# A change to a kernel

A Trainium2 kernel in Tile. Each change is traced through the code before it is run; then its result is given, and at the end why.

## The inputs

From the reference program:

~~~python
kernel_name = 'mk_seq_postln_d2_jaxref_r8_89d953'
~~~

The reference program's inputs, by name, type and shape:

~~~text
L0_attn_x: float32 [32, 256, 128]
L0_attn_w_qkv: float32 [384, 128]
L0_attn_w_out: float32 [128, 128]
L0_attn_b_out: float32 [128]
L0_ffn_W_fc: float32 [512, 128]
L0_ffn_ln_w: float32 [512]
L0_ffn_ln_b: float32 [512]
L0_ffn_W_proj: float32 [128, 512]
L1_attn_ln_g: float32 [128]
L1_attn_ln_b: float32 [128]
L1_attn_W_kv: float32 [128, 256]
L1_attn_W_x: float32 [16, 16]
L1_attn_W_xa: float32 [16, 16]
L1_attn_W_out: float32 [128, 128]
L1_ffn_w_gate: int32 [384, 128]
L1_ffn_w_up: int32 [384, 128]
L1_ffn_w_down: int32 [128, 384]
~~~

## The kernel

This version passes the check below.

~~~python
import math
from contextlib import ExitStack
import concourse.bass as bass
import concourse.tile as tile
from concourse import mybir
from concourse.masks import make_identity
from concourse._compat import with_exitstack
F32 = mybir.dt.float32
F32R = mybir.dt.float32r
I32 = mybir.dt.int32
AF = mybir.ActivationFunctionType
ALU = mybir.AluOpType
AX = mybir.AxisListType
PSUM = bass.MemoryType.PSUM
P = 128
D = 128
H = 16
S = 256
NB = 32
GB = 2
NG = NB // GB
GW = 2
NQK = 3
GT = GW * GB
TOK = GT * P
HID0 = 512
HID1 = 384
NC0 = HID0 // P
NC1 = HID1 // P
SCALE = 1.0 / 127.0
LN_EPS = 1e-5
VW = 129
@with_exitstack
def fused_kernel(
    ctx: ExitStack,
    tc: tile.TileContext,
    x,
    w_qkvT,
    w_outT,
    b_out,
    cos_t,
    sin_t,
    w_fcT,
    ln_w0,
    ln_b0,
    w_projT,
    ln_g1,
    ln_b1,
    w_kv,
    w_xT,
    w_out1,
    w_gateT,
    w_upT,
    w_downT,
    out,
):
    nc = tc.nc
    xv = x.rearrange("(g b p t) d -> g p b t d", g=NG, b=GB, p=P)
    ov = out.rearrange("(g b p t) d -> g p b t d", g=NG, b=GB, p=P)
    const = ctx.enter_context(tc.tile_pool(name="const", bufs=1))
    xpool = ctx.enter_context(tc.tile_pool(name="xpool", bufs=1))
    psA = ctx.enter_context(tc.tile_pool(name="psA", bufs=2, space=PSUM))
    psB = ctx.enter_context(tc.tile_pool(name="psB", bufs=2, space=PSUM))
    psC = ctx.enter_context(tc.tile_pool(name="psC", bufs=2, space=PSUM))
    psM = ctx.enter_context(tc.tile_pool(name="psM", bufs=2, space=PSUM))
    wk = ctx.enter_context(tc.tile_pool(name="wk", bufs=2))
    ep = ctx.enter_context(tc.tile_pool(name="ep", bufs=6))
    qkp = ctx.enter_context(tc.tile_pool(name="qkp", bufs=3))
    sm = ctx.enter_context(tc.tile_pool(name="sm", bufs=4))
    X = {}
    def load_x(g):
        X[g] = xpool.tile([P, GT, D], F32, tag="X", name=f"X{g}", bufs=7)
        nc.sync.dma_start(X[g].rearrange("p (b t) d -> p b t d", b=GB), xv[g])
    def cload(name, ap, shape, dt=F32, tag=None):
        t = const.tile(shape, dt, name=name) if tag is None else wk.tile(shape, dt, tag=tag, name=name)
        nc.sync.dma_start(t, ap)
        return t
    load_x(0)
    ident = const.tile([P, P], F32, name="ident")
    make_identity(nc, ident)
    wqkv = cload("wqkv", w_qkvT, [P, 3 * D])
    cosT = cload("cosT", cos_t, [P, 2 * D])
    sinT = cload("sinT", sin_t, [P, 2 * D])
    wout0 = cload("wout0", w_outT, [P, D])
    bout = cload("bout", b_out.rearrange("(o d) -> o d", o=1).broadcast_to([P, D]), [P, D])
    wfc_raw = cload("wfc_raw", w_fcT, [P, HID0], tag="t1")
    wpj_raw = cload("wpj_raw", w_projT.rearrange("(c p) d -> p c d", p=P), [P, NC0, D], tag="t2")
    lnw = cload("lnw", ln_w0.rearrange("(c p) -> p c", p=P), [P, NC0])
    lnb = cload("lnb", ln_b0.rearrange("(c p) -> p c", p=P), [P, NC0])
    lng1 = cload("lng1", ln_g1.rearrange("(p o) -> p o", o=1), [P, 1])
    lnb1 = cload("lnb1", ln_b1.rearrange("(p o) -> p o", o=1), [P, 1])
    wkv = cload("wkv", w_kv, [P, 2 * D])
    wx = cload("wx", w_xT.rearrange("(o h) g -> o (h g)", o=1).broadcast_to([P, H * H]), [P, H * H])
    wout1 = cload("wout1", w_out1, [P, D])
    wg_i = cload("wg_i", w_gateT, [P, HID1], I32, tag="xhi")
    wu_i = cload("wu_i", w_upT, [P, HID1], I32, tag="xlo")
    wd_i = cload("wd_i", w_downT.rearrange("(c p) d -> p c d", p=P), [P, NC1, D], I32, tag="gt")
    ones = const.tile([P, P], F32, name="ones")
    nc.vector.memset(ones, 1.0)
    nhalf = const.tile([P, 1], F32, name="nhalf")
    nc.vector.memset(nhalf, -0.5)
    zero8 = const.tile([8, S], F32, name="zero8")
    nc.vector.memset(zero8, 0.0)
    QKB = {}
    for l in range(2):
        for i in range(NQK):
            t = const.tile([P, 2, 4, S], F32R, name=f"QK{l}_{i}")
            nc.gpsimd.memset(t.bitcast(F32), 0.0)
            nc.sync.dma_start(
                t[3:P:16, 1].bitcast(F32).rearrange("p c (x t) -> p (c x) t", t=P),
                ones[0:8].unsqueeze(1).broadcast_to([8, 8, P]),
            )
            QKB[l, i] = t
    V0 = [const.tile([P, GW, H, 32], F32, name=f"V0_{i}") for i in range(3)]
    for t in V0:
        nc.gpsimd.memset(t, 0.0)
        for c in range(4):
            nc.gpsimd.memset(t[:, :, 4 * c : 4 * c + 4, 9 * (c % 2) + 8 : 9 * (c % 2) + 9], 1.0)
    V1 = [const.tile([P, GW, 4, VW], F32, name=f"V1_{i}") for i in range(3)]
    for t in V1:
        nc.gpsimd.memset(t[:, :, :, D : D + 1], 1.0)
    def ternary(raw, n, name):
        q = const.tile([P, n], F32R, name=name)
        rs = sm.tile([P, 1], F32, name=name + "_rs")
        nc.vector.tensor_reduce(rs, raw, AX.X, ALU.add, apply_absolute_value=True)
        ps = psM.tile([P, 512], F32, tag="m", name=name + "_ps")
        nc.tensor.matmul(ps[:, 0:1], ones, rs, start=True, stop=True)
        th = sm.tile([P, 1], F32, name=name + "_th")
        nth = sm.tile([P, 1], F32, name=name + "_nth")
        cnt = float(P * n)
        nc.vector.tensor_scalar(th, ps[:, 0:1], 1.0 / cnt, 1e-6, ALU.mult, ALU.add)
        nc.vector.tensor_scalar(nth, th, -0.5, None, ALU.mult)
        nc.vector.tensor_scalar(th, th, 0.5, None, ALU.mult)
        pos = wk.tile([P, n], F32, tag="tern", name=name + "_pos", bufs=1)
        nc.vector.tensor_scalar(pos, raw, th, None, ALU.is_gt)
        nc.vector.scalar_tensor_tensor(q, raw, nth, pos, ALU.is_lt, ALU.subtract)
        nc.vector.tensor_scalar(q, q.bitcast(F32), -1.0, None, ALU.mult)
        return q
    wfc = ternary(wfc_raw, HID0, "wfc")
    wpj = ternary(wpj_raw.rearrange("p c d -> p (c d)"), HID0, "wpj").rearrange("p (c d) -> p c d", c=NC0)
    cb_ps = psM.tile([P, 512], F32, tag="m", name="cb_ps")
    for c in range(NC0):
        nc.tensor.matmul(
            cb_ps[:, 0:1], wpj[:, c, :].bitcast(F32), lnb[:, c : c + 1], start=(c == 0), stop=(c == NC0 - 1)
        )
    cb = const.tile([P, 1], F32, name="cb")
    nc.vector.tensor_copy(cb, cb_ps[:, 0:1])
    wg = const.tile([P, HID1], F32R, name="wg")
    nc.vector.tensor_copy(wg, wg_i)
    wu = const.tile([P, HID1], F32R, name="wu")
    nc.vector.tensor_copy(wu, wu_i)
    wd = const.tile([P, NC1, D], F32, name="wd")
    nc.vector.tensor_copy(wd, wd_i)
    def stats(y, n, nm):
        st = sm.tile([P, n, 6], F32, tag="st", name=f"st{nm}")
        mv = sm.tile([P, n, 2], F32, tag="mv", name=f"mv{nm}")
        for t in range(n):
            nc.vector.bn_stats(st[:, t, :], y[:, t, :])
            nc.vector.bn_aggr(mv[:, t, :], st[:, t, :])
        rstd = sm.tile([P, n], F32, tag="rstd", name=f"rstd{nm}")
        nc.gpsimd.tensor_scalar(rstd, mv[:, :, 1], LN_EPS, None, ALU.add)
        nc.gpsimd.tensor_tensor(rstd, rstd, nhalf.broadcast_to([P, n]), ALU.pow)
        return mv, rstd
    def normalise(dst, y, mv, rstd, n, eng):
        for t in range(n):
            eng.tensor_scalar(
                dst[:, t, :], y[:, t, :], mv[:, t, 0:1], rstd[:, t : t + 1], ALU.subtract, ALU.mult
            )
    def layernorm(dst, y, n, nm, eng=None):
        mv, rstd = stats(y, n, nm)
        normalise(dst, y, mv, rstd, n, eng or nc.vector)
    def psm(nm, n=TOK):
        return psM.tile([P, n], F32, tag="m", name=nm)
    def transposes(src, n, nm):
        ps = psm(f"tp{nm}", n * P)
        for t in range(n):
            nc.tensor.transpose(ps[:, t * P : (t + 1) * P], src[:, t, :], ident)
        return ps
    QK = {}
    VV = {}
    ACC = {}
    def stack(l, b, hi, lo):
        q = QKB[l, b % NQK]
        QK[l, b] = q
        nc.sync.dma_start(q[3:P:16, 0].bitcast(F32), zero8.unsqueeze(1).broadcast_to([8, 4, S]))
        for c in range(4):
            rows = slice(32 * c, 32 * c + 32)
            for w in range(2):
                for s_ in range(3):
                    src = lo if s_ == 2 - w else hi
                    nc.sync.dma_start(q[s_:P:4, w, c, :].bitcast(F32), src[w][rows].bitcast(F32))
    def prep0(b):
        nm = f"p{b}"
        x2 = X[b // GB][:, GW * (b % GB) : GW * (b % GB) + GW, :]
        pt = transposes(x2, GW, nm)
        xT = wk.tile([P, S], F32, tag="xT", name=f"xT{nm}")
        nc.scalar.copy(xT, pt)
        yield
        ps = psm(f"pqk{nm}").rearrange("p (w t d) -> p w t d", w=2, t=GW)
        for w in range(2):
            for t in range(GW):
                nc.tensor.matmul(
                    ps[:, w, t, :], xT[:, t * P : (t + 1) * P], wqkv[:, w * D : (w + 1) * D], start=True, stop=True
                )
        t1 = wk.tile([P, 2, S], F32, tag="t1", name=f"t1{nm}")
        t2 = wk.tile([P, 2, S], F32, tag="t2", name=f"t2{nm}")
        ps2 = ps.rearrange("p w t d -> p w (t d)")
        nc.vector.tensor_tensor(t1, ps2, cosT.unsqueeze(1).broadcast_to([P, 2, S]), ALU.mult)
        ps3 = ps2.rearrange("p w (h e d) -> p w h e d", e=2, d=4)
        t23 = t2.rearrange("p w (h e d) -> p w h e d", e=2, d=4)
        sn3 = sinT.rearrange("p (h e d) -> p h e d", e=2, d=4)
        for e in range(2):
            nc.vector.tensor_tensor(
                t23[:, :, :, e, :],
                ps3[:, :, :, 1 - e, :],
                sn3[:, :, e, :].unsqueeze(1).broadcast_to([P, 2, 2 * H, 4]),
                ALU.mult,
            )
        yield
        pv = psm(f"pv{nm}", S).rearrange("p (t h d) -> p t h d", h=H, d=8)
        for t in range(GW):
            nc.tensor.matmul(
                pv[:, t].rearrange("p h d -> p (h d)"),
                xT[:, t * P : (t + 1) * P],
                wqkv[:, 2 * D : 3 * D],
                start=True,
                stop=True,
            )
        v0 = V0[b % 3]
        for ci in range(2):
            nc.scalar.copy(
                v0.rearrange("p t (cp x) k -> p t cp x k", cp=2)[:, :, :, 4 * ci : 4 * ci + 4, 9 * ci : 9 * ci + 8],
                pv.rearrange("p t (cp x) d -> p t cp x d", cp=2)[:, :, :, 4 * ci : 4 * ci + 4, :],
            )
        VV[0, b] = v0
        yield
        nc.gpsimd.tensor_tensor(t1, t1, t2, ALU.add)
        yield
        pt = psm(f"qT{nm}").rearrange("p (w t) -> p w t", w=2)
        for w in range(2):
            for t in range(GW):
                nc.tensor.transpose(pt[:, w, t * P : (t + 1) * P], t1[:, w, t * P : (t + 1) * P], ident)
        hi = wk.tile([P, 2, S], F32R, tag="qhi", name=f"qhi{nm}")
        lo = wk.tile([P, 2, S], F32R, tag="qlo", name=f"qlo{nm}")
        nc.scalar.copy(hi, pt)
        nc.vector.tensor_tensor(lo, pt, hi.bitcast(F32), ALU.subtract)
        yield
        stack(0, b, [hi[:, w] for w in range(2)], [lo[:, w] for w in range(2)])
        yield
    def prep1(b):
        nm = f"r{b}"
        x2 = X[b // GB][:, GW * (b % GB) : GW * (b % GB) + GW, :]
        xn = wk.tile([P, GW, D], F32, tag="xn", name=f"xn{nm}")
        mv, rstd = stats(x2, GW, nm)
        yield
        normalise(xn, x2, mv, rstd, GW, nc.vector)
        yield
        pt = transposes(xn, GW, nm)
        hT = wk.tile([P, S], F32, tag="xT", name=f"hT{nm}")
        nc.scalar.activation(hT, pt, AF.Identity, bias=lnb1, scale=lng1)
        yield
        ps = psm(f"pq{nm}")
        nc.tensor.matmul(ps[:, 0:S], wkv[:, 0:D], hT, start=True, stop=True)
        for t in range(GW):
            nc.tensor.matmul(
                ps[:, S + t * D : S + (t + 1) * D], hT[:, t * P : (t + 1) * P], wkv[:, D : 2 * D], start=True, stop=True
            )
        hi = wk.tile([P, 2, S], F32R, tag="qhi", name=f"qhi{nm}")[:, 0]
        lo = wk.tile([P, 2, S], F32R, tag="qlo", name=f"qlo{nm}")[:, 0]
        nc.scalar.copy(hi, ps[:, 0:S])
        nc.vector.tensor_tensor(lo, ps[:, 0:S], hi.bitcast(F32), ALU.subtract)
        v = wk.tile([P, GW, D], F32, tag="v1", name=f"v{nm}", bufs=3)
        nc.scalar.copy(v.rearrange("p t d -> p (t d)"), ps[:, S : 2 * S])
        VV[1, b] = v
        yield
        stack(1, b, [hi, hi], [lo, lo])
        yield
    def maxes(l, b):
        nm = f"{l}_{b}"
        q = QK[l, b]
        M = sm.tile([P, GW, H], F32, tag="M", name=f"M{nm}")
        for c in range(4):
            for r in range(4):
                h = 4 * c + r
                rr = slice(32 * r, 32 * r + 32)
                pa = psA.tile([P, 2, S], F32, tag="a", name=f"pa{nm}_{h}")
                for it in range(2):
                    nc.tensor.matmul(
                        pa[:, it, :],
                        q[rr, 0, c, it * P : (it + 1) * P],
                        q[rr, 1, c, :],
                        start=True,
                        stop=True,
                        tile_position=(32 * r, 0),
                    )
                nc.vector.tensor_reduce(M[:, :, h], pa, AX.X, ALU.max)
                yield
        MN = sm.tile([P, GW, H, 2], F32R, tag="MN", name=f"MN{nm}")
        nc.vector.tensor_scalar(MN[:, :, :, 0], M, -1.0, None, ALU.mult)
        nc.vector.scalar_tensor_tensor(
            MN[:, :, :, 1], M, -1.0, MN[:, :, :, 0].bitcast(F32), ALU.mult, ALU.subtract
        )
        pm = psm(f"pm{nm}", S)
        for t in range(GW):
            nc.tensor.transpose(
                pm[0:32, t * P : (t + 1) * P], MN[:, t].rearrange("p h x -> p (h x)").bitcast(F32), ident
            )
        mT = sm.tile([32, S], F32R, tag="mT", name=f"mT{nm}", bufs=2)
        nc.scalar.copy(mT, pm[0:32, :])
        for c in range(4):
            nc.sync.dma_start(q[3:P:16, 0, c, :].bitcast(F32), mT[8 * c : 8 * c + 8, :].bitcast(F32))
        yield
    def expo(l, b, c, r, scale):
        q = QK[l, b]
        rr = slice(32 * r, 32 * r + 32)
        pb = psB.tile([P, 2, S], F32, tag="b", name=f"pb{l}_{b}_{c}{r}")
        for jt in range(2):
            nc.tensor.matmul(
                pb[:, jt, :],
                q[rr, 1, c, jt * P : (jt + 1) * P],
                q[rr, 0, c, :],
                start=True,
                stop=True,
                tile_position=(32 * r, 0),
            )
        e = ep.tile([P, 2, S], F32, tag=f"e{l}", name=f"e{l}_{b}_{c}{r}", bufs=10 if l == 0 else 3)
        nc.scalar.activation(e, pb, AF.Exp, scale=scale)
        return e
    def attend0(b):
        v0 = VV[0, b]
        oT = wk.tile([P, 2, S], F32, tag="oT", name=f"oT{b}")
        ACC[0, b] = oT
        es = {}
        def flush(cp):
            po = psC.tile([P, S], F32, tag="c", name=f"po{b}_{cp}")
            for ci in range(2):
                for jt in range(2):
                    for r in range(4):
                        nc.tensor.matmul(
                            po[32 * r : 32 * r + 32, :],
                            v0[:, jt, 8 * cp + 4 * ci + r, :],
                            es[2 * cp + ci, r][:, jt, :],
                            start=(ci == 0 and jt == 0),
                            stop=(ci == 1 and jt == 1),
                            tile_position=(0, 32 * r),
                        )
            nc.scalar.copy(oT[:, cp, :], po)
        for c in range(4):
            for r in range(4):
                es[c, r] = expo(0, b, c, r, 1.0 / math.sqrt(8.0))
                if r == 0 and c == 2:
                    flush(0)
                yield
        flush(1)
        yield
    def post0(b):
        nm = f"q{b}"
        oT = ACC.pop((0, b))
        x2 = X[b // GB][:, GW * (b % GB) : GW * (b % GB) + GW, :]
        xb = wk.tile([P, GW, D], F32, tag="xb", name=f"xb{nm}")
        nc.gpsimd.tensor_tensor(xb, x2, bout.unsqueeze(1).broadcast_to([P, GW, D]), ALU.add)
        otok = wk.tile([P, GW, D], F32, tag="otok", name=f"otok{nm}")
        tp = psm(f"ot{nm}").rearrange("p (a k) -> p a k", k=P)
        for it in range(2):
            for cp in range(2):
                nc.tensor.transpose(tp[:, 2 * it + cp, :], oT[:, cp, it * P : (it + 1) * P], ident)
        tpv = tp.rearrange("p a (r k) -> p a r k", k=32)
        rd = sm.tile([P, 4, 2, 4], F32, tag="rd0", name=f"rd{nm}")
        ov4 = otok.rearrange("p t (cp k) -> p (t cp) k", cp=2)
        for ci in range(2):
            nc.vector.reciprocal(rd[:, :, ci, :], tpv[:, :, :, 9 * ci + 8])
            nc.vector.tensor_tensor(
                ov4[:, :, 32 * ci : 32 * ci + 32].rearrange("p a (r d) -> p a r d", d=8),
                tpv[:, :, :, 9 * ci : 9 * ci + 8],
                rd[:, :, ci, :].unsqueeze(3).broadcast_to([P, 4, 4, 8]),
                ALU.mult,
            )
        yield
        yield from outproj(b, otok, wout0, xb, nm)
    def outproj(b, otok, w, res, nm):
        x2 = X[b // GB][:, GW * (b % GB) : GW * (b % GB) + GW, :]
        pt = transposes(otok, GW, nm + "o")
        oTT = wk.tile([P, S], F32, tag="xT", name=f"oTT{nm}")
        nc.scalar.copy(oTT, pt)
        yield
        py = psm(f"py{nm}", S).rearrange("p (t d) -> p t d", d=D)
        for t in range(GW):
            nc.tensor.matmul(py[:, t, :], oTT[:, t * P : (t + 1) * P], w, start=True, stop=True)
        y = wk.tile([P, GW, D], F32, tag="y2", name=f"y{nm}")
        nc.vector.tensor_tensor(y, py, res, ALU.add)
        yield
        mv, rstd = stats(y, GW, nm)
        yield
        normalise(x2, y, mv, rstd, GW, nc.gpsimd)
        yield
    def split_T(x4, nm):
        pt = transposes(x4, GT, nm)
        hi = wk.tile([P, TOK], F32R, tag="xhi", name=f"xhi{nm}")
        lo = wk.tile([P, TOK], F32R, tag="xlo", name=f"xlo{nm}")
        nc.scalar.copy(hi, pt)
        nc.vector.tensor_tensor(lo, pt, hi.bitcast(F32), ALU.subtract)
        return hi, lo
    def ffn0(g):
        nm = f"f{g}"
        x4 = X[g]
        hi, lo = split_T(x4, nm)
        yield
        hn = wk.tile([P, GT, HID0], F32, tag="hn", name=f"hn{nm}", bufs=1)
        for t in range(GT):
            ph = psm(f"ph{nm}_{t}", HID0)
            nc.tensor.matmul(ph, hi[:, t * P : (t + 1) * P], wfc, start=True, stop=False)
            nc.tensor.matmul(ph, lo[:, t * P : (t + 1) * P], wfc, start=False, stop=True)
            nc.scalar.activation(hn[:, t, :], ph, AF.Gelu)
        yield
        st = sm.tile([P, GT, 6], F32, tag="st", name=f"st{nm}")
        mv = sm.tile([P, GT, 2], F32, tag="mv", name=f"mv{nm}")
        for t in range(GT):
            nc.vector.bn_stats(st[:, t, :], hn[:, t, :])
            nc.vector.bn_aggr(mv[:, t, :], st[:, t, :])
            yield
        rstd = sm.tile([P, GT], F32, tag="rstd", name=f"rstd{nm}")
        nc.gpsimd.tensor_scalar(rstd, mv[:, :, 1], LN_EPS, None, ALU.add)
        nc.gpsimd.tensor_tensor(rstd, rstd, nhalf.broadcast_to([P, GT]), ALU.pow)
        yield
        for t in range(GT):
            nc.vector.tensor_scalar(
                hn[:, t, :], hn[:, t, :], mv[:, t, 0:1], rstd[:, t : t + 1], ALU.subtract, ALU.mult
            )
            yield
        pp = psC.tile([P, TOK], F32, tag="c", name=f"pp{nm}")
        for c in range(NC0):
            pt = transposes(hn[:, :, c * P : (c + 1) * P], GT, f"{nm}_{c}")
            hh = wk.tile([P, TOK], F32R, tag="xhi", name=f"hh{nm}_{c}")
            hl = wk.tile([P, TOK], F32R, tag="xlo", name=f"hl{nm}_{c}")
            nc.scalar.activation(hh, pt, AF.Copy, scale=lnw[:, c : c + 1])
            nc.vector.scalar_tensor_tensor(hl, pt, lnw[:, c : c + 1], hh.bitcast(F32), ALU.mult, ALU.subtract)
            nc.tensor.matmul(pp, wpj[:, c, :], hh, start=(c == 0), stop=False)
            nc.tensor.matmul(pp, wpj[:, c, :], hl, start=False, stop=(c == NC0 - 1))
            yield
        yT = wk.tile([P, GT, P], F32, tag="gt", name=f"yT{nm}")
        nc.scalar.activation(yT.rearrange("p t d -> p (t d)"), pp, AF.Identity, bias=cb)
        yield
        pt = transposes(yT, GT, nm + "y")
        y = wk.tile([P, GT, D], F32, tag="y", name=f"y{nm}")
        nc.vector.tensor_tensor(y, pt.rearrange("p (t d) -> p t d", d=D), x4, ALU.add)
        yield
        mv, rstd = stats(y, GT, nm + "y")
        yield
        normalise(x4, y, mv, rstd, GT, nc.gpsimd)
        yield
    def attend1(b):
        v = VV[1, b]
        acc = wk.tile([P, GW, D], F32, tag="acc", name=f"acc{b}")
        ACC[1, b] = acc
        wx4 = wx.rearrange("p (h g) -> p h g", h=H)
        v4 = v.rearrange("p t (g d) -> p t g d", d=8)
        k = [0]
        def make_v(c):
            vv = V1[(4 * b + c) % 3]
            for jt in range(2):
                for hh in range(4):
                    nc.gpsimd.tensor_tensor(
                        vv[:, jt, hh, 0:D].rearrange("p (g d) -> p g d", d=8),
                        v4[:, jt],
                        wx4[:, 4 * c + hh, :].unsqueeze(2).broadcast_to([P, H, 8]),
                        ALU.mult,
                    )
            return vv
        vvs = {0: make_v(0), 1: make_v(1)}
        yield
        pend = []
        def flush(c, r, e):
            h = 4 * c + r
            pd = psC.tile([P, 2, S], F32, tag="c", name=f"pd{b}_{h}")
            for it in range(2):
                for jt in range(2):
                    nc.tensor.matmul(
                        pd[:, it, 0:VW],
                        e[:, jt, it * P : (it + 1) * P],
                        vvs[c][:, jt, r, :],
                        start=(jt == 0),
                        stop=(jt == 1),
                    )
            rd = sm.tile([P, 2], F32, tag="rd", name=f"rd{b}_{h}")
            nc.vector.reciprocal(rd, pd[:, :, D])
            for it in range(2):
                a = acc[:, it, :]
                if h == 0:
                    nc.vector.tensor_scalar(a, pd[:, it, 0:D], rd[:, it : it + 1], None, ALU.mult)
                else:
                    nc.vector.scalar_tensor_tensor(a, pd[:, it, 0:D], rd[:, it : it + 1], a, ALU.mult, ALU.add)
        for c in range(4):
            for r in range(4):
                e = expo(1, b, c, r, 1.0)
                if pend:
                    flush(*pend.pop())
                if r == 1 and c >= 1 and c + 1 < 4:
                    vvs[c + 1] = make_v(c + 1)
                pend.append((c, r, e))
                yield
        flush(*pend.pop())
        yield
    def post1(b):
        nm = f"s{b}"
        x2 = X[b // GB][:, GW * (b % GB) : GW * (b % GB) + GW, :]
        yield from outproj(b, ACC.pop((1, b)), wout1, x2, nm)
    def ffn1(g):
        nm = f"h{g}"
        x4 = X[g]
        hi, lo = split_T(x4, nm)
        yield
        hs = []
        for c in range(NC1):
            cs = slice(c * P, (c + 1) * P)
            pg = psm(f"pg{nm}_{c}")
            nc.tensor.matmul(pg, wg[:, cs], hi, start=True, stop=False)
            nc.tensor.matmul(pg, wg[:, cs], lo, start=False, stop=True)
            h = wk.tile([P, TOK], F32, tag=f"h{c}", name=f"h{nm}_{c}", bufs=1)
            nc.scalar.activation(h, pg, AF.Silu, scale=SCALE)
            hs.append(h)
        yield
        for c in range(NC1):
            cs = slice(c * P, (c + 1) * P)
            pu = psm(f"pu{nm}_{c}")
            nc.tensor.matmul(pu, wu[:, cs], hi, start=True, stop=False)
            nc.tensor.matmul(pu, wu[:, cs], lo, start=False, stop=True)
            nc.vector.scalar_tensor_tensor(hs[c], pu, SCALE, hs[c], ALU.mult, ALU.mult)
            yield
        py = psC.tile([P, GT, D], F32, tag="c", name=f"py{nm}")
        for t in range(GT):
            for c in range(NC1):
                nc.tensor.matmul(
                    py[:, t, :], hs[c][:, t * P : (t + 1) * P], wd[:, c, :], start=(c == 0), stop=(c == NC1 - 1)
                )
            if t % 2 == 1 and t < GT - 1:
                yield
        y = wk.tile([P, GT, D], F32, tag="y", name=f"y{nm}")
        nc.vector.scalar_tensor_tensor(y, py, SCALE, x4, ALU.mult, ALU.add)
        yield
        mv, rstd = stats(y, GT, nm)
        yield
        normalise(y, y, mv, rstd, GT, nc.gpsimd)
        nc.sync.dma_start(ov[g], y.rearrange("p (b t) d -> p b t d", b=GB))
        yield
    def ld(g):
        load_x(g)
        yield
    events = []
    def plan(gen, n, start, dur):
        gs = [None]
        def step(last):
            if gs[0] is None:
                gs[0] = gen()
            if last:
                for _ in gs[0]:
                    pass
            else:
                next(gs[0], None)
        for i in range(n):
            events.append((start + (i + 0.5) * dur / n, len(events), step, i == n - 1))
    for b in range(NB):
        g, o = b // GB, b % GB
        if o == 0 and g > 0:
            plan(lambda g=g: ld(g), 1, b - 1.5, 0.1)
        plan(lambda b=b: prep0(b), 6, b, 0.95)
        plan(lambda b=b: maxes(0, b), 17, b + 1.0, 1.0)
        plan(lambda b=b: attend0(b), 17, b + 2.2, 1.0)
        plan(lambda b=b: post0(b), 5, b + 3.25, 0.6)
        t1 = 2 * g + 5.95 + 0.5 * o
        plan(lambda b=b: prep1(b), 5, t1, 0.5)
        a1 = 2 * g + 6.5 + o
        plan(lambda b=b: maxes(1, b), 17, a1, 1.0)
        plan(lambda b=b: attend1(b), 18, a1 + 1.15, 1.0)
        plan(lambda b=b: post1(b), 4, a1 + 2.2, 0.4)
        if o == GB - 1:
            plan(lambda g=g: ffn0(g), 19, 2 * g + 4.9, 1.0)
            plan(lambda g=g: ffn1(g), 9, 2 * g + 10.1, 1.0)
    events.sort(key=lambda e: (e[0], e[1]))
    for _, _, step, last in events:
        step(last)
_NAMES = [
    "x", "w_qkvT", "w_outT", "b_out", "cos_t", "sin_t", "w_fcT", "ln_w0", "ln_b0", "w_projT",
    "ln_g1", "ln_b1", "w_kv", "w_xT", "w_out1", "w_gateT", "w_upT", "w_downT",
]
def _layout(inputs):
    import numpy as np
    perm = np.concatenate([8 * h + np.array([0, 2, 4, 6, 1, 3, 5, 7]) for h in range(H)])
    w = np.asarray(inputs["L0_attn_w_qkv"])
    rows = np.concatenate([perm, D + perm, 2 * D + np.arange(D)])
    inv = np.float32(1.0) / np.float32(10000.0) ** (np.arange(0, 8, 2, dtype=np.float32) / np.float32(8))
    ang = np.outer(np.arange(S, dtype=np.float32), inv.astype(np.float32)).astype(np.float32)
    cs, sn = np.cos(ang).astype(np.float32), np.sin(ang).astype(np.float32)
    cos8 = np.tile(np.concatenate([cs, cs], axis=1), (1, H))
    sin8 = np.tile(np.concatenate([-sn, sn], axis=1), (1, H))
    a = {
        "x": np.asarray(inputs["L0_attn_x"]).reshape(NB * S, D),
        "w_qkvT": w[rows].T,
        "w_outT": np.asarray(inputs["L0_attn_w_out"]).T,
        "b_out": inputs["L0_attn_b_out"],
        "cos_t": cos8.reshape(P, 2 * D),
        "sin_t": sin8.reshape(P, 2 * D),
        "w_fcT": np.asarray(inputs["L0_ffn_W_fc"]).T,
        "ln_w0": inputs["L0_ffn_ln_w"],
        "ln_b0": inputs["L0_ffn_ln_b"],
        "w_projT": np.asarray(inputs["L0_ffn_W_proj"]).T,
        "ln_g1": inputs["L1_attn_ln_g"],
        "ln_b1": inputs["L1_attn_ln_b"],
        "w_kv": inputs["L1_attn_W_kv"],
        "w_xT": np.asarray(inputs["L1_attn_W_x"]).T,
        "w_out1": inputs["L1_attn_W_out"],
        "w_gateT": np.asarray(inputs["L1_ffn_w_gate"]).T,
        "w_upT": np.asarray(inputs["L1_ffn_w_up"]).T,
        "w_downT": np.asarray(inputs["L1_ffn_w_down"]).T,
    }
    return {k: np.ascontiguousarray(v) for k, v in a.items()}
def kernel(**inputs):
    import numpy as np
    import concourse.bacc as bacc
    from concourse.bass_utils import run_bass_kernel_spmd
    laid = _layout(inputs)
    nc = bacc.Bacc("TRN2", target_bir_lowering=False, num_devices=1)
    arrays, args = {}, []
    for name in _NAMES:
        a = laid[name]
        arrays[f"in_{name}"] = a
        args.append(nc.dram_tensor(f"in_{name}", a.shape, mybir.dt.from_np(a.dtype), kind="ExternalInput").ap())
    args.append(nc.dram_tensor("out_0", (NB * S, D), F32, kind="ExternalOutput").ap())
    with tile.TileContext(nc) as tc:
        fused_kernel(tc, *args)
    r = run_bass_kernel_spmd(nc, [arrays], core_ids=[0])
    return np.asarray(r.results[0]["out_0"]).reshape(NB, S, D)
~~~

## The check

Each version is built for the chip and then run in the instruction-level simulator with its race detector on. The run must end, and the outputs must be finite and agree with the reference within bounds. A version can fail by a data race, a semaphore race, a deadlock, NaN or inf, wrong values, a read of memory that it has not written, or a refusal by the build. The simulator fills memory that was never written with NaN and refuses most reads of bytes that still belong to an earlier tile. Tile gives a tile its slot at its first write; tiles of one tag take their slots in the order in which the code first writes them, while other ready work may be reordered; a deadlock over slots is found when the kernel is built.

## Change 1, to the kernel above

~~~diff
--- before.py
+++ after.py
@@ -20,7 +20,7 @@
 GB = 2
 NG = NB // GB
 GW = 2
-NQK = 3
+NQK = 2
 GT = GW * GB
 TOK = GT * P
 HID0 = 512
@@ -72,7 +72,7 @@
         X[g] = xpool.tile([P, GT, D], F32, tag="X", name=f"X{g}", bufs=7)
         nc.sync.dma_start(X[g].rearrange("p (b t) d -> p b t d", b=GB), xv[g])
     def cload(name, ap, shape, dt=F32, tag=None):
-        t = const.tile(shape, dt, name=name) if tag is None else wk.tile(shape, dt, tag=tag, name=name)
+        t = const.tile(shape, dt, name=name) if tag is None else wk.tile(shape, dt, tag=tag, name=name, bufs=1 if tag in ("t1", "t2", "gt") else 2)
         nc.sync.dma_start(t, ap)
         return t
     load_x(0)
@@ -99,19 +99,19 @@
     nc.vector.memset(ones, 1.0)
     nhalf = const.tile([P, 1], F32, name="nhalf")
     nc.vector.memset(nhalf, -0.5)
-    zero8 = const.tile([8, S], F32, name="zero8")
+    zero8 = const.tile([8, TOK], F32, name="zero8")
     nc.vector.memset(zero8, 0.0)
     QKB = {}
     for l in range(2):
         for i in range(NQK):
-            t = const.tile([P, 2, 4, S], F32R, name=f"QK{l}_{i}")
+            t = const.tile([P, 2, 4, TOK], F32R, name=f"QK{l}_{i}")
             nc.gpsimd.memset(t.bitcast(F32), 0.0)
             nc.sync.dma_start(
                 t[3:P:16, 1].bitcast(F32).rearrange("p c (x t) -> p (c x) t", t=P),
-                ones[0:8].unsqueeze(1).broadcast_to([8, 8, P]),
+                ones[0:8].unsqueeze(1).broadcast_to([8, 4 * GT, P]),
             )
             QKB[l, i] = t
-    V0 = [const.tile([P, GW, H, 32], F32, name=f"V0_{i}") for i in range(3)]
+    V0 = [const.tile([P, GW, H, 32], F32, name=f"V0_{i}") for i in range(2)]
     for t in V0:
         nc.gpsimd.memset(t, 0.0)
         for c in range(4):
@@ -131,7 +131,7 @@
         nc.vector.tensor_scalar(th, ps[:, 0:1], 1.0 / cnt, 1e-6, ALU.mult, ALU.add)
         nc.vector.tensor_scalar(nth, th, -0.5, None, ALU.mult)
         nc.vector.tensor_scalar(th, th, 0.5, None, ALU.mult)
-        pos = wk.tile([P, n], F32, tag="tern", name=name + "_pos", bufs=1)
+        pos = wk.tile([P, n], F32, tag="hn", name=name + "_pos", bufs=1)
         nc.vector.tensor_scalar(pos, raw, th, None, ALU.is_gt)
         nc.vector.scalar_tensor_tensor(q, raw, nth, pos, ALU.is_lt, ALU.subtract)
         nc.vector.tensor_scalar(q, q.bitcast(F32), -1.0, None, ALU.mult)
@@ -179,101 +179,107 @@
     QK = {}
     VV = {}
     ACC = {}
-    def stack(l, b, hi, lo):
-        q = QKB[l, b % NQK]
-        QK[l, b] = q
-        nc.sync.dma_start(q[3:P:16, 0].bitcast(F32), zero8.unsqueeze(1).broadcast_to([8, 4, S]))
+    def stack(l, g, hi, lo):
+        q = QKB[l, g % NQK]
+        for b in range(GB):
+            QK[l, GB * g + b] = q[:, :, :, b * S : (b + 1) * S]
+        nc.sync.dma_start(q[3:P:16, 0].bitcast(F32), zero8.unsqueeze(1).broadcast_to([8, 4, TOK]))
         for c in range(4):
             rows = slice(32 * c, 32 * c + 32)
             for w in range(2):
                 for s_ in range(3):
                     src = lo if s_ == 2 - w else hi
                     nc.sync.dma_start(q[s_:P:4, w, c, :].bitcast(F32), src[w][rows].bitcast(F32))
-    def prep0(b):
-        nm = f"p{b}"
-        x2 = X[b // GB][:, GW * (b % GB) : GW * (b % GB) + GW, :]
-        pt = transposes(x2, GW, nm)
-        xT = wk.tile([P, S], F32, tag="xT", name=f"xT{nm}")
+            yield
+    def prep0(g):
+        nm = f"p{g}"
+        x4 = X[g]
+        pt = transposes(x4, GT, nm)
+        xT = wk.tile([P, TOK], F32, tag="xT", name=f"xT{nm}")
         nc.scalar.copy(xT, pt)
         yield
-        ps = psm(f"pqk{nm}").rearrange("p (w t d) -> p w t d", w=2, t=GW)
+        t1 = wk.tile([P, 2, TOK], F32, tag="t1", name=f"t1{nm}", bufs=1)
+        t2 = wk.tile([P, 2, TOK], F32, tag="t2", name=f"t2{nm}", bufs=1)
         for w in range(2):
-            for t in range(GW):
+            ps = psm(f"pqk{nm}_{w}")
+            for t in range(GT):
                 nc.tensor.matmul(
-                    ps[:, w, t, :], xT[:, t * P : (t + 1) * P], wqkv[:, w * D : (w + 1) * D], start=True, stop=True
+                    ps[:, t * D : (t + 1) * D],
+                    xT[:, t * P : (t + 1) * P],
+                    wqkv[:, w * D : (w + 1) * D],
+                    start=True,
+                    stop=True,
                 )
-        t1 = wk.tile([P, 2, S], F32, tag="t1", name=f"t1{nm}")
-        t2 = wk.tile([P, 2, S], F32, tag="t2", name=f"t2{nm}")
-        ps2 = ps.rearrange("p w t d -> p w (t d)")
-        nc.vector.tensor_tensor(t1, ps2, cosT.unsqueeze(1).broadcast_to([P, 2, S]), ALU.mult)
-        ps3 = ps2.rearrange("p w (h e d) -> p w h e d", e=2, d=4)
-        t23 = t2.rearrange("p w (h e d) -> p w h e d", e=2, d=4)
-        sn3 = sinT.rearrange("p (h e d) -> p h e d", e=2, d=4)
-        for e in range(2):
+            ps2 = ps.rearrange("p (b k) -> p b k", b=GB)
             nc.vector.tensor_tensor(
-                t23[:, :, :, e, :],
-                ps3[:, :, :, 1 - e, :],
-                sn3[:, :, e, :].unsqueeze(1).broadcast_to([P, 2, 2 * H, 4]),
+                t1[:, w].rearrange("p (b k) -> p b k", b=GB),
+                ps2,
+                cosT.unsqueeze(1).broadcast_to([P, GB, S]),
                 ALU.mult,
             )
-        yield
-        pv = psm(f"pv{nm}", S).rearrange("p (t h d) -> p t h d", h=H, d=8)
-        for t in range(GW):
+            ps3 = ps2.rearrange("p b (h e d) -> p b h e d", e=2, d=4)
+            t23 = t2[:, w].rearrange("p (b h e d) -> p b h e d", b=GB, e=2, d=4)
+            sn3 = sinT.rearrange("p (h e d) -> p h e d", e=2, d=4)
+            for e in range(2):
+                nc.vector.tensor_tensor(
+                    t23[:, :, :, e, :],
+                    ps3[:, :, :, 1 - e, :],
+                    sn3[:, :, e, :].unsqueeze(1).broadcast_to([P, GB, 2 * H, 4]),
+                    ALU.mult,
+                )
+            nc.gpsimd.tensor_tensor(t1[:, w], t1[:, w], t2[:, w], ALU.add)
+            yield
+        pv = psm(f"pv{nm}")
+        for t in range(GT):
             nc.tensor.matmul(
-                pv[:, t].rearrange("p h d -> p (h d)"),
+                pv[:, t * D : (t + 1) * D],
                 xT[:, t * P : (t + 1) * P],
                 wqkv[:, 2 * D : 3 * D],
                 start=True,
                 stop=True,
             )
-        v0 = V0[b % 3]
-        for ci in range(2):
-            nc.scalar.copy(
-                v0.rearrange("p t (cp x) k -> p t cp x k", cp=2)[:, :, :, 4 * ci : 4 * ci + 4, 9 * ci : 9 * ci + 8],
-                pv.rearrange("p t (cp x) d -> p t cp x d", cp=2)[:, :, :, 4 * ci : 4 * ci + 4, :],
-            )
-        VV[0, b] = v0
-        yield
-        nc.gpsimd.tensor_tensor(t1, t1, t2, ALU.add)
-        yield
-        pt = psm(f"qT{nm}").rearrange("p (w t) -> p w t", w=2)
+        v = wk.tile([P, GT, D], F32, tag="v0", name=f"v{nm}")
+        nc.scalar.copy(v.rearrange("p t d -> p (t d)"), pv)
+        VV[0, g] = v
+        yield
+        hi = wk.tile([P, 2, TOK], F32R, tag="qhi", name=f"qhi{nm}", bufs=1)
+        lo = wk.tile([P, 2, TOK], F32R, tag="qlo", name=f"qlo{nm}", bufs=1)
         for w in range(2):
-            for t in range(GW):
-                nc.tensor.transpose(pt[:, w, t * P : (t + 1) * P], t1[:, w, t * P : (t + 1) * P], ident)
-        hi = wk.tile([P, 2, S], F32R, tag="qhi", name=f"qhi{nm}")
-        lo = wk.tile([P, 2, S], F32R, tag="qlo", name=f"qlo{nm}")
-        nc.scalar.copy(hi, pt)
-        nc.vector.tensor_tensor(lo, pt, hi.bitcast(F32), ALU.subtract)
-        yield
-        stack(0, b, [hi[:, w] for w in range(2)], [lo[:, w] for w in range(2)])
-        yield
-    def prep1(b):
-        nm = f"r{b}"
-        x2 = X[b // GB][:, GW * (b % GB) : GW * (b % GB) + GW, :]
-        xn = wk.tile([P, GW, D], F32, tag="xn", name=f"xn{nm}")
-        mv, rstd = stats(x2, GW, nm)
-        yield
-        normalise(xn, x2, mv, rstd, GW, nc.vector)
-        yield
-        pt = transposes(xn, GW, nm)
-        hT = wk.tile([P, S], F32, tag="xT", name=f"hT{nm}")
+            pt = psm(f"qT{nm}_{w}")
+            for t in range(GT):
+                nc.tensor.transpose(pt[:, t * P : (t + 1) * P], t1[:, w, t * P : (t + 1) * P], ident)
+            nc.scalar.copy(hi[:, w], pt)
+            nc.vector.tensor_tensor(lo[:, w], pt, hi[:, w].bitcast(F32), ALU.subtract)
+            yield
+        yield from stack(0, g, [hi[:, 0], hi[:, 1]], [lo[:, 0], lo[:, 1]])
+    def prep1(g):
+        nm = f"r{g}"
+        x4 = X[g]
+        xn = wk.tile([P, GT, D], F32, tag="xn", name=f"xn{nm}", bufs=1)
+        mv, rstd = stats(x4, GT, nm)
+        yield
+        normalise(xn, x4, mv, rstd, GT, nc.vector)
+        yield
+        pt = transposes(xn, GT, nm)
+        hT = wk.tile([P, TOK], F32, tag="xT", name=f"hT{nm}")
         nc.scalar.activation(hT, pt, AF.Identity, bias=lnb1, scale=lng1)
         yield
         ps = psm(f"pq{nm}")
-        nc.tensor.matmul(ps[:, 0:S], wkv[:, 0:D], hT, start=True, stop=True)
-        for t in range(GW):
+        nc.tensor.matmul(ps, wkv[:, 0:D], hT, start=True, stop=True)
+        hi = wk.tile([P, 2, TOK], F32R, tag="qhi", name=f"qhi{nm}", bufs=1)[:, 0]
+        lo = wk.tile([P, 2, TOK], F32R, tag="qlo", name=f"qlo{nm}", bufs=1)[:, 0]
+        nc.scalar.copy(hi, ps)
+        nc.vector.tensor_tensor(lo, ps, hi.bitcast(F32), ALU.subtract)
+        yield
+        yield from stack(1, g, [hi, hi], [lo, lo])
+        pv = psm(f"pv{nm}")
+        for t in range(GT):
             nc.tensor.matmul(
-                ps[:, S + t * D : S + (t + 1) * D], hT[:, t * P : (t + 1) * P], wkv[:, D : 2 * D], start=True, stop=True
-            )
-        hi = wk.tile([P, 2, S], F32R, tag="qhi", name=f"qhi{nm}")[:, 0]
-        lo = wk.tile([P, 2, S], F32R, tag="qlo", name=f"qlo{nm}")[:, 0]
-        nc.scalar.copy(hi, ps[:, 0:S])
-        nc.vector.tensor_tensor(lo, ps[:, 0:S], hi.bitcast(F32), ALU.subtract)
-        v = wk.tile([P, GW, D], F32, tag="v1", name=f"v{nm}", bufs=3)
-        nc.scalar.copy(v.rearrange("p t d -> p (t d)"), ps[:, S : 2 * S])
-        VV[1, b] = v
-        yield
-        stack(1, b, [hi, hi], [lo, lo])
+                pv[:, t * D : (t + 1) * D], hT[:, t * P : (t + 1) * P], wkv[:, D : 2 * D], start=True, stop=True
+            )
+        v = wk.tile([P, GT, D], F32, tag="v1", name=f"v{nm}")
+        nc.scalar.copy(v.rearrange("p t d -> p (t d)"), pv)
+        VV[1, g] = v
         yield
     def maxes(l, b):
         nm = f"{l}_{b}"
@@ -323,11 +329,18 @@
                 stop=True,
                 tile_position=(32 * r, 0),
             )
-        e = ep.tile([P, 2, S], F32, tag=f"e{l}", name=f"e{l}_{b}_{c}{r}", bufs=10 if l == 0 else 3)
+        e = ep.tile([P, 2, S], F32, tag=f"e{l}", name=f"e{l}_{b}_{c}{r}", bufs=9 if l == 0 else 3)
         nc.scalar.activation(e, pb, AF.Exp, scale=scale)
         return e
     def attend0(b):
-        v0 = VV[0, b]
+        v0 = V0[b % 2]
+        vc = VV[0, b // GB][:, GW * (b % GB) : GW * (b % GB) + GW, :].rearrange("p t (cp x d) -> p t cp x d", cp=2, d=8)
+        v0v = v0.rearrange("p t (cp x) k -> p t cp x k", cp=2)
+        for ci in range(2):
+            for t in range(GW):
+                nc.gpsimd.tensor_copy(
+                    v0v[:, t, :, 4 * ci : 4 * ci + 4, 9 * ci : 9 * ci + 8], vc[:, t, :, 4 * ci : 4 * ci + 4, :]
+                )
         oT = wk.tile([P, 2, S], F32, tag="oT", name=f"oT{b}")
         ACC[0, b] = oT
         es = {}
@@ -357,7 +370,7 @@
         nm = f"q{b}"
         oT = ACC.pop((0, b))
         x2 = X[b // GB][:, GW * (b % GB) : GW * (b % GB) + GW, :]
-        xb = wk.tile([P, GW, D], F32, tag="xb", name=f"xb{nm}")
+        xb = wk.tile([P, GW, D], F32, tag="xb", name=f"xb{nm}", bufs=1)
         nc.gpsimd.tensor_tensor(xb, x2, bout.unsqueeze(1).broadcast_to([P, GW, D]), ALU.add)
         otok = wk.tile([P, GW, D], F32, tag="otok", name=f"otok{nm}")
         tp = psm(f"ot{nm}").rearrange("p (a k) -> p a k", k=P)
@@ -437,11 +450,11 @@
             nc.tensor.matmul(pp, wpj[:, c, :], hh, start=(c == 0), stop=False)
             nc.tensor.matmul(pp, wpj[:, c, :], hl, start=False, stop=(c == NC0 - 1))
             yield
-        yT = wk.tile([P, GT, P], F32, tag="gt", name=f"yT{nm}")
+        yT = wk.tile([P, GT, P], F32, tag="gt", name=f"yT{nm}", bufs=1)
         nc.scalar.activation(yT.rearrange("p t d -> p (t d)"), pp, AF.Identity, bias=cb)
         yield
         pt = transposes(yT, GT, nm + "y")
-        y = wk.tile([P, GT, D], F32, tag="y", name=f"y{nm}")
+        y = wk.tile([P, GT, D], F32, tag="y", name=f"y{nm}", bufs=1)
         nc.vector.tensor_tensor(y, pt.rearrange("p (t d) -> p t d", d=D), x4, ALU.add)
         yield
         mv, rstd = stats(y, GT, nm + "y")
@@ -449,7 +462,7 @@
         normalise(x4, y, mv, rstd, GT, nc.gpsimd)
         yield
     def attend1(b):
-        v = VV[1, b]
+        v = VV[1, b // GB][:, GW * (b % GB) : GW * (b % GB) + GW, :]
         acc = wk.tile([P, GW, D], F32, tag="acc", name=f"acc{b}")
         ACC[1, b] = acc
         wx4 = wx.rearrange("p (h g) -> p h g", h=H)
@@ -509,15 +522,14 @@
         x4 = X[g]
         hi, lo = split_T(x4, nm)
         yield
-        hs = []
+        hn = wk.tile([P, NC1, TOK], F32, tag="hn", name=f"hn{nm}", bufs=1)
+        hs = [hn[:, c, :] for c in range(NC1)]
         for c in range(NC1):
             cs = slice(c * P, (c + 1) * P)
             pg = psm(f"pg{nm}_{c}")
             nc.tensor.matmul(pg, wg[:, cs], hi, start=True, stop=False)
             nc.tensor.matmul(pg, wg[:, cs], lo, start=False, stop=True)
-            h = wk.tile([P, TOK], F32, tag=f"h{c}", name=f"h{nm}_{c}", bufs=1)
-            nc.scalar.activation(h, pg, AF.Silu, scale=SCALE)
-            hs.append(h)
+            nc.scalar.activation(hs[c], pg, AF.Silu, scale=SCALE)
         yield
         for c in range(NC1):
             cs = slice(c * P, (c + 1) * P)
@@ -534,7 +546,7 @@
                 )
             if t % 2 == 1 and t < GT - 1:
                 yield
-        y = wk.tile([P, GT, D], F32, tag="y", name=f"y{nm}")
+        y = wk.tile([P, GT, D], F32, tag="y", name=f"y{nm}", bufs=1)
         nc.vector.scalar_tensor_tensor(y, py, SCALE, x4, ALU.mult, ALU.add)
         yield
         mv, rstd = stats(y, GT, nm)
@@ -558,23 +570,22 @@
                 next(gs[0], None)
         for i in range(n):
             events.append((start + (i + 0.5) * dur / n, len(events), step, i == n - 1))
-    for b in range(NB):
-        g, o = b // GB, b % GB
-        if o == 0 and g > 0:
-            plan(lambda g=g: ld(g), 1, b - 1.5, 0.1)
-        plan(lambda b=b: prep0(b), 6, b, 0.95)
-        plan(lambda b=b: maxes(0, b), 17, b + 1.0, 1.0)
-        plan(lambda b=b: attend0(b), 17, b + 2.2, 1.0)
-        plan(lambda b=b: post0(b), 5, b + 3.25, 0.6)
-        t1 = 2 * g + 5.95 + 0.5 * o
-        plan(lambda b=b: prep1(b), 5, t1, 0.5)
-        a1 = 2 * g + 6.5 + o
-        plan(lambda b=b: maxes(1, b), 17, a1, 1.0)
-        plan(lambda b=b: attend1(b), 18, a1 + 1.15, 1.0)
-        plan(lambda b=b: post1(b), 4, a1 + 2.2, 0.4)
-        if o == GB - 1:
-            plan(lambda g=g: ffn0(g), 19, 2 * g + 4.9, 1.0)
-            plan(lambda g=g: ffn1(g), 9, 2 * g + 10.1, 1.0)
+    for g in range(NG):
+        T = 2.0 * g
+        if g > 0:
+            plan(lambda g=g: ld(g), 1, T - 0.6, 0.1)
+        plan(lambda g=g: prep0(g), 10, T, 1.9)
+        plan(lambda g=g: ffn0(g), 19, T + 5.6, 1.2)
+        plan(lambda g=g: prep1(g), 9, T + 6.8, 1.1)
+        plan(lambda g=g: ffn1(g), 9, T + 11.5, 1.2)
+        for o in range(GB):
+            b = GB * g + o
+            plan(lambda b=b: maxes(0, b), 17, T + o + 2.0, 1.0)
+            plan(lambda b=b: attend0(b), 17, T + o + 3.15, 1.0)
+            plan(lambda b=b: post0(b), 5, T + o + 4.2, 0.4)
+            plan(lambda b=b: maxes(1, b), 17, T + o + 7.9, 1.0)
+            plan(lambda b=b: attend1(b), 18, T + o + 9.05, 1.0)
+            plan(lambda b=b: post1(b), 4, T + o + 10.1, 0.4)
     events.sort(key=lambda e: (e[0], e[1]))
     for _, _, step, last in events:
         step(last)
~~~

### Trace

1. The diff, in order.
- `NQK` goes 3 to 2; `cload` gives tags t1, t2 and gt one buffer.
- `zero8` and the QK tiles widen from S=256 to TOK=512 columns; the ones DMA has 16 blocks of 128; `V0` has 2 tiles.
- `pos` moves from tag "tern" to "hn" (bufs=1).
- `stack`, `prep0` and `prep1` work per group of 4 token tiles; qhi, qlo, t1, t2 and xn get bufs=1; V goes through the new tag v0 and through tag v1, which loses its bufs=3.
- e0 drops to 9 buffers; `attend0` fills `V0[b % 2]` by GpSimd copies; xb, gt and y get bufs=1.
- `ffn1` drops h0..h2 and puts its three pieces into one tile of tag "hn", bufs=1, which `ffn0` also uses.
- The plan is rewritten per group, with T=2g.

2. Space, in bytes per partition. Const: the weights and small tables before zero8 come to 8192 (ident, wqkv, cos, sin, wout0, bout, wkv, wx, wout1, ones), zero8 2048, QK 4 x 16384 = 65536, V0 8192, V1 3 x 4128 = 12384, wfc and wpj 4096, wg, wu and wd 4608, six small tiles padded 192: 105248. X is 7 x 2048 = 14336. wk: t1+t2 8192, xhi+xlo 8192, gt 2048, hn 8192, xT 4096, v0 4096, qhi+qlo 8192, xn 2048, v1 4096, oT 4096, xb 1024, otok, y2, y and acc 2048 each: 62464. ep: 18432 + 6144 = 24576. sm: about 5632. Total 212256 against about 208 KiB, the usable size which the Trainium skill's SBUF page gives after the DMA scratch. It fits, with a few hundred bytes to spare.

3. QK reuse at layer 0. `prep0` yields ten times: xT, two for w, pv, two for hi/lo, four in `stack`. The first stack step is index 6, at T+6.5 x 0.19 = T+1.235. For group g+2 that is T+5.235 on the same tile. The last `expo` read of group g, o=1, comes at T+4.15+15.5/17 = T+5.06. The last stack step is T+1.805, before `maxes(0)` at T+2.03. The reads precede the overwrite in code order, so Tile orders them.

4. QK reuse at layer 1. Stack starts at T+6.8+4.5 x 0.122 = T+7.35; `maxes(1)` begins after T+7.9. The last `expo` is at T+10.05+16.5/18 = T+10.97, and group g+2 overwrites at T+11.35. Closed likewise.

5. V0 and the new copies. `nc.gpsimd.tensor_copy` goes from an SBUF tile "v0" to SBUF, three free dimensions at most; no PSUM operand. The ones columns 8 and 17 stay untouched: `9 * ci : 9 * ci + 8` covers 0-7 and 9-16. `VV[0, g]` is written at step 3 of `prep0`, T+0.665, and read at T+3.15 and T+4.15; the tile two groups later is written at T+4.665. Order holds.

6. Does tag qhi with one buffer stall? `prep1(g-3)` writes its hi at T-6+6.8+3.5 x 0.122 = T+1.228, while `prep0(g)` reads its own hi by stack DMAs from T+1.235 to T+1.805. The later tile must wait for those DMAs. They need only hi and lo, already made, and q, whose earlier readers (group g-2) were traced by T+1.06. None needs a PSUM slot from after the blocked copy. Only one "m" tile, `ps`, is held meanwhile. This wait resolves.

7. Does tag hn with one buffer stall in the same way? `ffn0(g)` has 19 steps over 1.2 from T+5.6. Its step 1 runs `hn = wk.tile([P, GT, HID0], F32, tag="hn"...` and the Gelu writes, at T+5.6+1.5 x 0.06316 = T+5.695. `ffn1(g-3)` starts at 2(g-3)+11.5 = T+5.5 with 9 steps over 1.2; its step 1 holds the new hn tile, at T+5.5+1.5 x 0.1333 = T+5.700. So for each g from 3 to 15 the Gelu writes come first in code and take the only slot; the ffn1 tile is next.
For g=3: T=6, ffn0(3) writes hn at 11.695, ffn1(0) at 11.700. For g=15 the pair is 35.695 and 35.700.

8. When is the ffn0 hn released? Its steps are: split 0, Gelu 1, statistics 2-5, rstd 6, normalise 7-10, and the four c steps 11-14. `pt = transposes(hn[:, :, c * P : (c + 1) * P], GT, ...)` reads hn at steps 11 to 14, T+6.33 to T+6.52. Release needs all four, each writing a tile of tag "m", which has `bufs=2`.

9. What does blocked `ffn1` hold? In one step it traces, for c = 0, 1, 2: `pg = psm(...)`, two matmuls into pg, then `nc.scalar.activation(hs[c], pg, AF.Silu, scale=SCALE)`. All three Silu outputs are slices of the one hn tile without a slot. The matmuls need only wg, hi and lo, made at T+5.567, so pg_0 takes one m slot and pg_1 the other. Neither can be released, since its reader cannot write. pg_2 is third in the m queue.

10. Can other work break this? Tiles of one tag are first written in code order. The ffn0 transposes at T+6.33 get m tiles after pg_0, pg_1 and pg_2. With two m slots both held by pg_0 and pg_1, no later m tile is ever written. Reordering of ready work does not help: statistics and normalisation of ffn0 finish, but its transposes have no slot. The cycle is: Silu waits for the hn slot; hn waits for the transposes of `ffn0`; they wait for an m slot; m waits for Silu. The removed per-chunk tags h0..h2 had kept the Silu output off this slot.

11. Remaining places. X: loaded at T-0.6 and finished by ffn1 near T+12.4, so about seven live tiles; a load only waits. Tag y: ffn1's y at T+6.37 and ffn0's at T+6.64 are ordered. `pos` in hn and `wd_i` in gt finish at start-up.

12. Weighing: the hn/m cycle arises first at g=3 and needs no unlucky schedule, only the sorted event order and the slot counts. Space is tight but sums below the limit. The forecast is that the build finds the slot deadlock, at `ffn0(3)` against `ffn1(0)`.

Verdict before the run: it deadlocks (chance of passing: 5 in 100).

### Result

The version deadlocked.

~~~text
DeadlockException: Deadlock detected!
Tile X7_5561 (needed by I-5562, InstDMACopy from kernel.py::73) is waiting for a slot of tag 'X' of pool 'xpool' (bufs=7); all of that tag's slots are held by X0_85, X1_266, X2_483, X3_1013, X4_1706, X5_2638, X6_4066.
Tile xbq9_5402 (needed by I-5403, InstTensorTensor from kernel.py::374) is waiting for a slot of tag 'xb' of pool 'wk' (bufs=1); all of that tag's slots are held by xbq8_4636.
Tile pgh0_2_4293 (needed by I-4294, InstMatmult from kernel.py::530) is waiting for a slot of tag 'm' of pool 'psM' (bufs=2); all of that tag's slots are held by pgh0_0_4285, pgh0_1_4289.
Tile hnh0_4284 (needed by I-4288, InstActivation from kernel.py::532) is waiting for a slot of tag 'hn' of pool 'wk' (bufs=1); all of that tag's slots are held by hnf3_4267.
Tile MN1_5_5898 (needed by I-5899, InstTensorScalarPtr from kernel.py::305) is waiting for a slot of tag 'MN' of pool 'sm' (bufs=4); all of that tag's slots are held by MN0_10_5229, MN0_9_4470, MN1_3_4403, MN1_4_5170.
If the tiles on a line above must be live at the same time, raise bufs= for their tag or give some of them another tag.
  line 639, in kernel: with tile.TileContext(nc) as tc:
~~~

## Trying a fix

Steps 7 to 10 found this: hnh0_4284 waits for the single hn slot of hnf3_4267, while pgh0_0_4285 and pgh0_1_4289 fill tag m and stop pgh0_2_4293. Shared hn needs disjoint uses; separate buffers would exceed the few hundred spare bytes, so ffn1 moves in the plan.

~~~diff
--- before.py
+++ after.py
@@ -578,5 +578,5 @@
         plan(lambda g=g: ffn0(g), 19, T + 5.6, 1.2)
         plan(lambda g=g: prep1(g), 9, T + 6.8, 1.1)
-        plan(lambda g=g: ffn1(g), 9, T + 11.5, 1.2)
+        plan(lambda g=g: ffn1(g), 9, T + 12.4, 1.2)
         for o in range(GB):
             b = GB * g + o
~~~

ffn1 now uses hn from T+12.60 to T+13.27, after ffn0(g+3) reads it last at T+12.52 and before ffn0(g+4) writes at T+13.70. Its last X read precedes the load at T+13.45, so seven buffers suffice. Tags y and c no longer overlap between the two FFNs. Space is unchanged. The older qhi wait still resolves. A hidden space or race fault remains the main risk. Chance of passing: 88 in 100.

The patched version passed the check.

The pass confirms that separating the `hn` uses in the plan clears the deadlock; the patched version was not run on a chip. The patch cures the fault and keeps the shared tag, giving up most of the planned `ffn0`/`ffn1` overlap (T+12.47 to T+12.77 remains) and holding X longer. Separate `h{c}` tags would also do once room is freed. The forecast's "Tags y and c no longer overlap" is wrong for y: its planned uses were already apart, 12.37 to 12.63 against 12.64.

## Why change 1 failed

The rule, from the text of the check and Tile's release of a tile after all its accessors: tiles of one tag are first written in code order, and a slot is freed only after its tile's last access. A wait for a slot resolves if the holder's remaining accesses, with every slot, result and place in the code order of first writes that they wait for, need nothing that comes only after the waiting tile gets the slot, and are not themselves in or behind another cycle of waits. In the first kernel the separate tags `h0` to `h2` kept the Silu writes of `ffn1` out of such a wait.

On a chip. The build stops while the instructions are being ordered, so no program exists and nothing reaches a chip.

The trace in hindsight. The forecast before the first run was right. Steps 7 to 10 decided it: step 7 by the order 11.695 before 11.700, steps 8 and 9 by the held slots, step 10 by the closed cycle.

The recounted sum of step 2 is 212256 bytes with a few hundred spare, and the patched version, with the same tiles, passed, so space was no fault. It also keeps the one-buffer qhi of step 6 and the V0 copies of step 5, so neither failed the check. The X wait was no separate fault: the patched version keeps the seven buffers and the load times.

To carry over. When a change moves a tile onto a tag that another stage uses, compute the planned times of both stages' first writes and last reads; if they interleave, and the tag has too few buffers for both, check whether the waiting stage already holds slots of any other tag, in PSUM or SBUF, without which the holder cannot finish.
